# A change to a kernel

A Trainium2 kernel in raw Bass. Each change is traced through the code before it is run; then its result is given, and at the end why.

## The inputs

From the reference program:

~~~python
kernel_name = 'mk_gps_d1_gnn_r8_88f187'
~~~

The reference program's inputs, by name, type and shape:

~~~text
x: float32 [12500, 256]
src: int32 [212500]
dst: int32 [212500]
L0_gnn_weight: float32 [512, 256]
L0_gnn_bias: float32 [256]
L0_mix_Wqkv: float32 [1536, 256]
L0_mix_Wout: float32 [256, 512]
L0_mix_bout: float32 [256]
L0_ffn_W_gat: float32 [256, 16]
L0_ffn_att_src: float32 [4, 4]
L0_ffn_att_dst: float32 [4, 4]
L0_ffn_b_gat: float32 [16]
L0_ffn_ln_gamma: float32 [16]
L0_ffn_ln_beta: float32 [16]
L0_ffn_W1: float32 [4, 256, 512]
L0_ffn_b1: float32 [4, 512]
L0_ffn_W2: float32 [4, 512, 256]
L0_ffn_b2: float32 [4, 256]
L0_ffn_edge_index: int32 [2, 131072]
~~~

## The kernel

This version passes the check below. Parts that the changes do not touch are left out, as marked.

~~~python
import concourse.bass as bass
from concourse import mybir
from contextlib import ExitStack
f32 = mybir.dt.float32
i32 = mybir.dt.int32
bf16 = mybir.dt.bfloat16
ALU = mybir.AluOpType
ACT = mybir.ActivationFunctionType
AX = mybir.AxisListType
N, D = 12500, 256
NP = 125
NT = N // NP
NG = NT // 4
P = 128
EG = 212500
EF = 131072
GC = 1664
GJ = GC // P
FC = EF // P
HEADS, DH = 8, 64
INNER = HEADS * DH
NE = 4
RH = 4
ROW = 28
REC = 24
FAR = 16000.0
NEG = -1.0e30
MAGIC = 12582912.0
EPS = 1e-5
GU = 16
HU = GU // 2
SPANS = GC // GU
QUAD = 4
ID_BITS = 14
ID_MASK = (1 << ID_BITS) - 1
KEY_ONE = 1 << 30
AD_ROWS = EF + N + (P - NP) * NT
RES_ROWS = EF + 1 + P
LEVELS = 17
LANE_LEVELS = 10
W = 64
NB = FC // W
NBUF = 3
YR = 8
AR = 4
FT = 20
FG = NT // FT
NS = 2 * SPANS
MIX_AT = NT + 3
HISTS = FC // 8
POST_AT = 2 * SPANS + 4 - NT
SPANS_AT = SPANS - NT // 2
PLACES_AT = HISTS + 4
LN_TILES = -(-N // P)
LB = 14
LN_FIRST, LN_STEP = 28, 12
LN_BATCHES = LN_TILES // LB
LN_LEFT = N - (LN_TILES - 1) * P
def walk(eng, last, stages):
    on = lambda s: tuple(begin <= s - lag < end for lag, begin, end, _ in stages)
    def half(s, i):
        for works, (lag, _, _, emit) in zip(on(s), stages):
            if works:
                k = s - lag
                emit(k + i * 4, k // 2 + i * 2, k % 2, k // 2 % 2)
# ... lines 66 to 79 left out
def wait_after(eng, sem, value):
    if not (isinstance(value, int) and value <= 0):
        eng.wait_ge(sem, value)
def repeat(eng, count, body):
    with eng.If(count > 0):
        with eng.Fori(0, count) as i:
            body(i)
def to_all(row):
    return row.broadcast_to([P, row.shape[1]])
def along(a, n):
    return a.rearrange("p (m o) -> p m o", o=1).broadcast_to([a.shape[0], a.shape[1], n])
def row_of(a, n):
    return a.rearrange("(o f) -> o f", o=1).broadcast_to([NP, n])
def swaps_before(level):
    if level <= LANE_LEVELS:
        return 0
    home = LANE_LEVELS * (LANE_LEVELS + 1) // 2
    return home + sum(2 + (m - LANE_LEVELS) + LANE_LEVELS for m in range(LANE_LEVELS + 1, level))
def unit_after(b):
    t = int((b + 1) * 5.65) + 3
    return t if t % 4 < 2 else t + 4 - t % 4
def build(nc, x, src, dst, gnn_w, gnn_b, wqkv, wkv_t, wout_t, bout, w_gat, att_src, att_dst,
          b_gat, ln_g, ln_b, w1, b1, w2, b2, fedge, out):
    ctx = ExitStack()
    with ctx:
        sb = lambda name, shape, dt=f32: ctx.enter_context(nc.sbuf_tensor(name, shape, dt))
        pb = lambda name, shape, dt=f32: ctx.enter_context(nc.psum_tensor(name, shape, dt))
        sem = lambda name: ctx.enter_context(nc.semaphore(name))
        dram = lambda name, shape, dt=f32: nc.dram_tensor(name, shape, dt, kind="Internal").ap()
# ... lines 109 to 122 left out
        iota_j = sb("iota_j", [P, P])
# ... lines 124 to 130 left out
        wkv = arena[:, 4096:6144].rearrange("p (k f) -> p k f", k=2)
# ... lines 132 to 151 left out
        PS = [pb(f"PS{k}", [P, 512]) for k in range(8)]
        graph = ExitStack()
        gb = lambda name, shape, dt=f32: graph.enter_context(nc.sbuf_tensor(name, shape, dt))
# ... lines 155 to 167 left out
        flat = setup.enter_context(nc.sbuf_tensor("flat", [P, 18176], f32))[:]
        at = [0]
        def take(cols, dt=f32):
            v = flat[:, at[0]:at[0] + cols]
            at[0] += cols
            assert at[0] <= 18176
            return v if dt == f32 else v.bitcast(dt)
# ... lines 175 to 194 left out
        with nc.Block() as block:
            @block.sync
            def _(sp):
                FULL = EG // (P * P) * P * P
# ... lines 199 to 203 left out
                for t_i, a in ((gd_i, dst), (gs_i, src)):
                    sp.dma_start(t_i[:, 0:GJ - 1, :], a[0:FULL].rearrange("(j p e) -> p j e", p=P, e=P)).then_inc(s_gd, 16)
                    sp.dma_start(t_i[0:rows, GJ - 1, :], a[FULL:FULL + rows * P].rearrange("(p e) -> p e", e=P)).then_inc(s_gd, 16)
                    sp.dma_start(t_i[rows:rows + 1, GJ - 1, 0:left - rows * P],
                                 a[FULL + rows * P:EG].rearrange("(p e) -> p e", p=1)).then_inc(s_gd, 16)
                sp.dma_start(wkv, wkv_t.rearrange("(k p) f -> p k f", p=P)).then_inc(s_w, 16)
                sp.dma_start(wq, wqkv[0:INNER, :].rearrange("(k p) f -> p k f", p=P)).then_inc(s_w, 16)
                sp.dma_start(wo, wout_t.rearrange("(k p) f -> p k f", p=P)).then_inc(s_w, 16)
                sp.dma_start(wg[:], gnn_w.rearrange("(k p) f -> p k f", p=P)).then_inc(s_w, 16)
# ... lines 213 to 224 left out
            def _(pool):
                nc.gpsimd.memset(wide[:], 0.0)
                nc.gpsimd.memset(above[:], 1.0)
                nc.gpsimd.memset(ones[:], 1.0)
                nc.gpsimd.iota(iota_j[:], [[1, P]], base=0, channel_multiplier=0, allow_small_or_imprecise_dtypes=True)
                nc.gpsimd.iota(iota_p[:], [[0, 1]], base=0, channel_multiplier=1, allow_small_or_imprecise_dtypes=True)
                nc.gpsimd.iota(neg_first[:], [[-NP, NT]], base=0, channel_multiplier=0, allow_small_or_imprecise_dtypes=True)
# ... lines 232 to 239 left out
            def _(dve):
# ... lines 241 to 245 left out
                def copy_out(first, last):
                    for k in range(first, last):
                        _, to, n = turned[k]
                        dve.wait_ge(s_tr, k + 1)
                        v.tensor_copy(to, PS[k % 2][:, 0:n * P]).then_inc(s_trc, 1)
                dve.wait_ge(s_gd, 96)
                v.tensor_copy(g_f, gd_i)
# ... lines 253 to 282 left out
                def no_less(n, f):
                    f(hold[:, holds[0]:holds[0] + n])
                    holds[0] += n
# ... lines 286 to 302 left out
                dve.wait_ge(s_w, 9 * 16)
                heads = wkv.rearrange("p k (h e) -> p (k h) e", e=DH)
                v.tensor_reduce(small[:, 0:32], heads, AX.X, ALU.add)
                v.drain()
                v.tensor_scalar(small[:, 0:32], small[:, 0:32], 1.0 / DH, None, ALU.mult)
                v.drain()
                v.tensor_tensor(heads, heads, along(small[:, 0:32], DH), ALU.subtract)
                v.tensor_tensor(bias_x[:], bias_x[:], bout_b[:], ALU.add)
                v.drain()
# ... lines 312 to 319 left out
            def _(pe):
                pe.wait_ge(s_const, 2)
                pe.wait_ge(s_gf, 1)
                for k, (of, _, n) in enumerate(turned):
                    if k >= 2:
                        pe.wait_ge(s_trc, k - 1)
                    for q in range(n):
                        last = nc.tensor.transpose(PS[k % 2][:, q * P:(q + 1) * P], of[:, q, :], ident)
                    last.then_inc(s_tr, 1)
        setup.close()
        with ExitStack() as stage, nc.Block() as block:
            one = lambda name, shape, dt=f32: stage.enter_context(nc.sbuf_tensor(name, shape, dt))
            ev = lambda name: stage.enter_context(nc.semaphore(name))
# ... lines 333 to 342 left out
            AGAIN = PS[2]
# ... lines 344 to 351 left out
            def ln_rows(a, b):
                m = LB - (b == LN_BATCHES - 1)
                parts = [(a[b * LB * P:(b * LB + m) * P, :].rearrange("(j p) d -> p j d", p=P), x_all[:, b * LB:b * LB + m, :])]
                if m < LB:
                    parts.append((a[N - LN_LEFT:N, :], x_all[0:LN_LEFT, LN_TILES - 1, :]))
                return parts
            TR = PS[0:2]
# ... lines 359 to 368 left out
            def chunks_again(eng):
                return eng.value_load(gplan[0:1, SPANS:SPANS + 1], min_val=0, max_val=GC)
            def if_any(eng, count, body):
                with eng.If(count > 0):
                    body(count)
# ... lines 374 to 384 left out
                def add_again(count):
                    pool.wait_ge(s_xs, (LN_BATCHES + 1) * 16)
                    with pool.Fori(0, count) as c:
                        pool.wait_ge(s_ai, c * 16 + 16)
                        pool.sem_inc(s_gate, 1)
                        pool.indirect_dma_start(out=again_row[:, 0:D], out_offset=None, in_=xn_rows,
                                                in_offset=bass.IndirectOffsetOnAxis(ap=again_i[:, 0:1], axis=0)).then_inc(s_ar, 16)
# ... lines 392 to 408 left out
                def add_again(count):
                    with sp.Fori(0, count) as c:
                        sp.wait_ge(s_af, c + 1)
                        sp.dma_start(again_i[:], gsrc[:, bass.ds(c, 1)]).then_inc(s_ai, 16)
                    sp.wait_ge(s_af, GC + 1)
                    sp.dma_start(sum_rows[N + P:2 * N + P, :].rearrange("(t p) c -> p t c", p=NP), all_sums).then_inc(s_as, 16)
                    sp.wait_ge(s_as, 16)
                if_any(sp, chunks_again(sp), add_again)
            @block.vector
            def _(dve):
# ... lines 419 to 432 left out
                def exchange(k, bit):
                    pairs = lambda a: a.rearrange("p (a two s) -> p a two s", two=2, s=1 << bit)
                    of, to = pairs(keys[k % 2]), pairs(keys[(k + 1) % 2])
                    v.tensor_tensor(to[:, :, 0, :], of[:, :, 0, :], of[:, :, 1, :], ALU.min)
                    last = v.tensor_tensor(to[:, :, 1, :], of[:, :, 0, :], of[:, :, 1, :], ALU.max)
                    calls[0] += 1
                    return last
                def first_norm():
                    b = calls[1]
                    if b < LN_BATCHES and calls[0] >= LN_FIRST + LN_STEP * b:
                        dve.wait_ge(s_sd, b + 1)
                        v.reciprocal(rs[:, of_batch(b)], sd[:, of_batch(b)]).then_inc(s_rs, 1)
                        calls[1] += 1
                def turn(k, trip):
                    dve.wait_ge(s_ps, 2 * trip + 1)
                    v.tensor_copy(keys[(k + 1) % 2][:, 0:512], TR[0][:, :])
                    dve.wait_ge(s_ps, 2 * trip + 2)
                    v.tensor_copy(keys[(k + 1) % 2][:, 512:1024], TR[1][:, :])
                    v.drain()
# ... lines 452 to 499 left out
                v.tensor_scalar(lane[:, 0:1], node[:, FC - 1:FC], 1.0, None, ALU.add).then_inc(s_nl, 1)
                v.tensor_tensor(keep[:, 1:FC], node[:, 1:FC], node[:, 0:FC - 1], ALU.is_equal)
                v.memset(keep[:, 0:1], 0.0)
                v.tensor_scalar(free, node, node[:, 0:1], None, ALU.is_equal)
                v.drain()
                v.tensor_scalar(gap[:], keep[:], 1.0, -NEG, ALU.subtract, ALU.mult)
# ... lines 506 to 508 left out
                v.drain()
                v.tensor_tensor(lane[:, 3:4], lane[:, 2:3], node[:, 0:1], ALU.is_equal)
                v.tensor_scalar(lane[:, 4:5], lane[:, 1:2], float(FC), None, ALU.is_equal)
                v.scalar_tensor_tensor(out=lane[:, 5:6], in0=iota_p[:], scalar=float(FC), in1=lane[:, 1:2], op0=ALU.mult, op1=ALU.add)
                v.drain()
                v.tensor_tensor(lane[:, 4:5], lane[:, 4:5], lane[:, 3:4], ALU.mult)
                def add_again(count):
# ... lines 516 to 520 left out
                    with dve.Fori(0, count) as c:
                        with dve.Fori(0, NT) as t:
                            v.tensor_scalar(again_rel[:], gdst[:, bass.ds(c, 1)], neg_first[:, bass.ds(t, 1)], None, ALU.add)
                            v.drain()
                            v.tensor_scalar(again_oh[:], iota_j[:, 0:NP], again_rel[:], None, ALU.is_equal).then_inc(s_ao, 1)
                            dve.wait_ge(s_ap, c * NT + t + 1)
                            this = all_sums[:, bass.ds(t, 1), :].rearrange("p o c -> p (o c)")
# ... lines 528 to 532 left out
            def _(act):
                a = nc.scalar.activation
                for b in range(LN_BATCHES):
                    act.wait_ge(s_xa[b], 16 if b < LN_BATCHES - 1 else 32)
                    for j in range(b * LB, (b + 1) * LB):
                        a(off[:, j - b * LB, :], x_all[:, j, :], ACT.Copy, scale=-1.0 / D, accum_out=nm[:, j:j + 1])
                    act.drain()
                    for j in range(b * LB, (b + 1) * LB):
                        a(off[:, j - b * LB, :], x_all[:, j, :], ACT.Square, bias=nm[:, j:j + 1], accum_out=vs[:, j:j + 1])
                    act.drain()
                    a(sd[:, of_batch(b)], vs[:, of_batch(b)], ACT.Sqrt, bias=eps_c[:], scale=1.0 / D).then_inc(s_sd, 1)
# ... lines 544 to 558 left out
                def add_again(count):
                    with pe.Fori(0, count) as c:
                        with pe.Fori(0, NT) as t:
                            pe.wait_ge(s_ar, c * 16 + 16)
                            pe.wait_ge(s_ao, c * NT + t + 1)
                            nc.tensor.matmul(AGAIN[0:NP, 0:D + 1], again_oh[:], again_row[:], start=True, stop=True).then_inc(s_ap, 1)
                if_any(pe, chunks_again(pe), add_again)
        with ExitStack() as stage, nc.Block() as block:
            one = lambda name, shape, dt=f32: stage.enter_context(nc.sbuf_tensor(name, shape, dt))
            two = lambda name, shape, dt=f32: [one(f"{name}{u}", shape, dt) for u in range(2)]
            ev = lambda name: stage.enter_context(nc.semaphore(name))
            ring = lambda name, shape, dt=f32: [[one(f"{name}{w}{h}", shape, dt) for h in range(2)] for w in range(2)]
            rows, oh = ring("rows", [P, HU, D + 1]), ring("oh", [P, HU, P])
            rel = [one(f"rel{h}", [P, HU]) for h in range(2)]
            at_first, kept = two("at_first", [P, 1]), two("kept", [P, D + 1])
            m_in, rdeg = two("m_in", [NP, D + 1]), one("rdeg", [NP, 1])
            x_n, x_t = two("x_n", [NP, D]), two("x_t", [P, 2 * NP])
            k_sb, v_sb, sq = two("k_sb", [NP, INNER]), two("v_sb", [NP, INNER]), one("sq", [NP, 2, INNER])
            ss, rr = two("ss", [NP, 16]), two("rr", [NP, 8])
            dt_sb = one("dt_sb", [P, 4, P])
            u_sb = one("u_sb", [P, 4, D])
            cnt_s, upto, none = one("cnt_s", [NT, NP]), one("upto", [NT, NP]), one("none", [NT, NP])
            from_s, last_s, some, spare = (one(n, [NT, NP]) for n in ("from_s", "last_s", "some", "spare"))
            s_t, p_t, x_in = two("s_t", [P, 2 * NP]), two("p_t", [P, 2 * NP]), two("x_in", [NP, D])
            ssq, rstd = two("ssq", [NP, 1]), two("rstd", [NP, 1])
            gsq = one("gsq", [NP, D])
            x1, x2, x2_t = two("x1", [P, D]), two("x2", [NP, D]), two("x2_t", [P, 2 * NP])
            st6, mv, rt = two("st6", [NP, 6]), two("mv", [NP, 2]), two("rt", [NP, ROW])
            nothing = one("nothing", [P, REC])
            SUM, XT, CNT, DT, KP, VP = PS[0], PS[1], PS[2], PS[3], PS[4:6], PS[6:8]
            UP, MP = PS[4:6], PS[6]
            ST, GM, X2, H = PS[1], PS[4:6], PS[6], PS[7]
            s_ini = ev("s_ini")
            s_sp = ev("s_sp")
            s_ohr, s_used = [ev(f"s_ohr{h}") for h in range(2)], [ev(f"s_used{h}") for h in range(2)]
            s_rows = [[ev(f"s_rows{w}{q}") for q in range(GU // QUAD)] for w in range(2)]
            s_kept = ev("s_kept")
            s_ms = ev("s_ms")
            s_mean = ev("s_mean")
            s_ml = [ev(f"s_ml{u}") for u in range(2)]
            s_xl = [ev(f"s_xl{u}") for u in range(2)]
            s_turn = ev("s_turn")
            s_turnc = ev("s_turnc")
            s_ts = [ev(f"s_ts{u}") for u in range(2)]
            s_kv = ev("s_kv")
            s_sq = ev("s_sq")
            s_ss = ev("s_ss")
            s_kc = ev("s_kc")
            s_rt = ev("s_rt")
            s_vn = ev("s_vn")
            s_dt = ev("s_dt")
# ... lines 610 to 633 left out
            def _(sp):
# ... lines 635 to 638 left out
                def load(j, _, u, w):
                    sp.wait_ge(s_turn, j + 1)
                    sp.dma_start(x_n[u][:], xn_rows[bass.ds(j * NP, NP), :]).then_inc(s_xl[u], 16)
                def store_turned(j, _, u, w):
                    sp.wait_ge(s_turnc, j + 2)
                    sp.dma_start(xn_turned[bass.ds(j, 1), :, :].rearrange("o p c -> p (o c)"), x_t[u][:]).then_inc(s_ts[u], 16)
                def load_second(_, t, u, w):
                    sp.wait_ge(s_mixd, 4)
                    for e in range(NE):
                        sp.dma_start(w2_sb[:, e, :, :], w2[e].rearrange("(k p) f -> p k f", p=P)).then_inc(s_w2, 16)
                def load_first(_, t, u, w):
                    sp.wait_ge(s_ohm, 2 + 2 * HISTS)
                    for e in range(NE):
                        sp.dma_start(w1_sb[:, :, e, :], w1[e].rearrange("(k p) f -> p k f", p=P)).then_inc(s_w1, 16)
                def store_sums(s, g, h, w):
                    if h == 0:
                        sp.wait_ge(s_kept, g + 2)
                        wait_after(sp, s_ms, g * 16)
                        node = sp.value_load(gplan[0:1, bass.ds(g, 1)], min_val=0, max_val=N - 1)
                        sp.dma_start(sum_rows[bass.ds(node, P), :], kept[w][:]).then_inc(s_ms, 16)
                def load_sums(j, t, u, w):
                    sp.wait_ge(s_ms, (t + (SPANS_AT + u)) * 16)
                    wait_after(sp, s_st, j - 1)
                    sp.dma_start(m_in[u][:], sum_rows[bass.ds(base + j * NP, NP), :]).then_inc(s_ml[u], 16)
                def load_post(j, _, u, w):
                    sp.wait_ge(s_x2, j + 1)
                    if isinstance(j, int) and j < 2:
                        sp.wait_ge(s_ts[u], 16 * NT // 2)
                    sp.dma_start(x_in[u][:], x[bass.ds(j * NP, NP), :]).then_inc(s_pl[u], 16)
                    sp.dma_start(p_t[u][:], xn_turned[bass.ds(j, 1), :, :].rearrange("o p c -> p (o c)")).then_inc(s_pl[u], 16)
                def store_x1(j, _, u, w):
                    sp.wait_ge(s_x2, j + 3)
                    sp.dma_start(x1_rows[bass.ds(j, 1), :, :].rearrange("o p c -> p (o c)"), x1[u][:]).then_inc(s_x1s[u], 16)
                def store_x2(j, _, u, w):
                    sp.wait_ge(s_x2c, j + 2)
                    sp.dma_start(x2_turned[bass.ds(j, 1), :, :].rearrange("o p c -> p (o c)"), x2_t[u][:]).then_inc(s_x2s[u], 16)
                def store_rt(j, _, u, w):
                    sp.wait_ge(s_hc, j + 2)
                    sp.dma_start(route_rows[bass.ds(j * NP, NP), :], rt[u][:]).then_inc(s_rts[u], 16)
# ... lines 678 to 689 left out
            def _(pool):
                nc.gpsimd.iota(spare[:], [[1, NP]], base=EF, channel_multiplier=NP, allow_small_or_imprecise_dtypes=True).then_inc(s_sp, 1)
                for s in range(NS):
                    g, h, w = s // 2, s % 2, s // 2 % 2
                    pool.wait_ge(s_used[h], g + 1)
                    for q in range(HU):
                        pool.indirect_dma_start(out=rows[w][h][:, q, 0:D], out_offset=None, in_=xn_rows,
                                                in_offset=bass.IndirectOffsetOnAxis(ap=gsrc[:, s * HU + q:s * HU + q + 1], axis=0)
                                                ).then_inc(s_rows[w][(h * HU + q) // QUAD], 16)
                for t in range(NT):
                    pool.wait_ge(s_hc, t + 2)
                    pool.indirect_dma_start(out=ad_rows, out_offset=bass.IndirectOffsetOnAxis(ap=start_i[:, t:t + 1], axis=0),
                                            in_=ad_all[:, t, :], in_offset=None).then_inc(s_ads, 16)
            @block.vector
            def _(dve):
                v = nc.vector
                for h in range(2):
                    for w in range(2):
                        v.memset(rows[w][h][:, :, D:D + 1], 1.0)
                    v.memset(x1[h][:], 0.0)
                    v.memset(rt[h][:], 1.0)
                v.memset(nothing[:, 0:20], 0.0)
                v.memset(nothing[:, 20:REC], NEG)
                v.memset(ad_all[:], 0.0)
                v.memset(dt_sb[:], 0.0)
                v.memset(none[:], 0.0)
                v.drain()
                for w in range(2):
                    v.memset(kept[w][:], 0.0)
                v.drain()
                dve.sem_inc(s_ini, 1)
                dve.sem_inc(s_vn, 2)
                dve.sem_inc(s_x1, 1)
                dve.sem_inc(s_x2, 2)
                dve.sem_inc(s_hc, 1)
                def one_hot(s, g, h, w):
                    v.drain()
                    v.tensor_scalar(rel[h][:], gdst[:, bass.ds(s * HU, HU)], neg_node[:, bass.ds(g, 1)], None, ALU.add)
                    v.drain()
                    dve.wait_ge(s_used[h], g + 1)
                    if h == 0:
                        v.tensor_tensor(at_first[w][:], step[:, bass.ds(g, 1)], iota_p[:], ALU.is_equal)
                    for q in range(HU):
                        last = v.tensor_scalar(oh[w][h][:, q, :], iota_j[:], rel[h][:, q:q + 1], None, ALU.is_equal)
                    last.then_inc(s_ohr[h], 1)
                def mean(j, _, u, w):
                    dve.wait_ge(s_ml[u], (j - u) * 8 + 16)
                    v.tensor_scalar(rdeg[:], m_in[u][:, D:D + 1], 1.0, None, ALU.max)
                    v.drain()
                    v.reciprocal(rdeg[:], rdeg[:])
                    v.drain()
                    v.tensor_scalar(m_in[u][:, 0:D], m_in[u][:, 0:D], rdeg[:], None, ALU.mult).then_inc(s_mean, 1)
                def spread(j, _, u, w):
                    dve.wait_ge(s_sq, j + 1)
                    v.tensor_reduce(ss[u][:], sq[:].rearrange("p s (h e) -> p (s h) e", e=DH), AX.X, ALU.add).then_inc(s_ss, 1)
                def values(j, _, u, w):
                    dve.wait_ge(s_rt, j + 1)
                    v.reciprocal(ss[u][:], ss[u][:])
                    v.drain()
                    v.tensor_tensor(rr[u][:], ss[u][:, 0:8], ss[u][:, 8:16], ALU.mult)
                    v.drain()
                    dve.wait_ge(s_dt, j + 1)
                    v.tensor_tensor(v_sb[u][:].rearrange("p (h e) -> p h e", e=DH),
                                    VP[u][0:NP, :].rearrange("p (h e) -> p h e", e=DH), along(rr[u][:], DH),
                                    ALU.mult).then_inc(s_vn, 1)
                def hist(i, _, u, w):
                    for h in range(2):
                        dve.wait_ge(s_ohm, i * 2 + (h + 1))
                        for to, of, n in ((oh_hi, hi_e, NT), (oh_lo, lo_e, NP)):
                            last = v.tensor_tensor(to[:, 4 * h:4 * h + 4, :],
                                                   iota_j[:, 0:n].rearrange("p (o n) -> p o n", o=1).broadcast_to([P, 4, n]),
                                                   along(of[:, bass.ds(i * 8 + 4 * h, 4)], n), ALU.is_equal)
                        last.then_inc(s_oh, 1)
                def mixed(_, t, u, w):
                    dve.wait_ge(s_mixp, 1)
                    for lo in (0, DH):
                        last = v.tensor_scalar(dt_sb[lo:lo + DH, :, lo:lo + DH],
                                               DT[lo:lo + DH, :].rearrange("p (q d) -> p q d", q=4)[:, :, lo:lo + DH],
                                               1.0 / N, None, ALU.mult)
                    last.then_inc(s_mixd, 1)
                    for q in range(2):
                        dve.wait_ge(s_mixp, q + 2)
                        v.tensor_copy(u_sb[:, 2 * q:2 * q + 2, :], UP[q][:, :].rearrange("p (q f) -> p q f", q=2)).then_inc(s_mixd, 1)
                    dve.wait_ge(s_mixp, 4)
                    v.tensor_copy(mix[:], MP[:, :].rearrange("p (k f) -> p k f", k=2)).then_inc(s_mixd, 1)
                def places(_, t, u, w):
                    dve.wait_ge(s_plp, 1)
                    v.tensor_copy(cnt_s[:], CNT[0:NT, 0:NP])
                    v.drain()
                    v.tensor_tensor_scan(out=upto[:], data0=cnt_s[:], data1=none[:], initial=0.0, op0=ALU.add, op1=ALU.add).then_inc(s_pld, 1)
# ... lines 780 to 783 left out
                    dve.wait_ge(s_plp, 2)
                    v.tensor_copy(small[0:NT, 32:33], CNT[0:NT, 511:512])
                    v.drain()
                    v.tensor_scalar(from_s[:], from_s[:], small[0:NT, 32:33], None, ALU.add)
# ... lines 788 to 796 left out
                    dve.wait_ge(s_plp, 3)
                    v.tensor_copy(start_i[0:NP, :], CNT[0:NP, P:P + NT])
                    v.tensor_copy(end_i[0:NP, :], CNT[0:NP, P + NT:P + 2 * NT])
                def residual(j, _, u, w):
                    dve.wait_ge(s_nrm, j + 1)
                    dve.wait_ge(s_pl[u], (j - u) * 16 + 32)
                    wait_after(dve, s_x1s[u], (j - u) * 8)
                    G, MX = GM[u][0:NP, 0:D], GM[u][0:NP, D:2 * D]
# ... lines 805 to 816 left out
                def second_norm(j, _, u, w):
                    dve.wait_ge(s_std, j + 1)
                    v.reciprocal(rstd[u][:], rstd[u][:])
                    v.drain()
                    v.tensor_scalar(x2[u][:], x1[u][0:NP, :], mv[u][:, 0:1], rstd[u][:], ALU.subtract, ALU.mult).then_inc(s_x2, 1)
                def router_row(j, _, u, w):
                    dve.wait_ge(s_h, j + 1)
                    wait_after(dve, s_rts[u], (j - u) * 8)
                    v.tensor_copy(rt[u][:, 0:20].rearrange("p (h e) -> p h e", e=5)[:, :, 0:4],
                                  H[0:NP, 0:16].rearrange("p (h e) -> p h e", e=4))
                    v.tensor_copy(ad_all[0:NP, bass.ds(j, 1), :].rearrange("p o h -> p (o h)"), H[0:NP, 20:24])
                    v.tensor_copy(rt[u][:, 20:ROW], H[0:NP, 16:24]).then_inc(s_hc, 1)
# ... lines 829 to 834 left out
            def _(act):
                a = nc.scalar.activation
                act.sem_inc(s_turnc, 1)
                act.sem_inc(s_kept, 1)
                act.sem_inc(s_stc, 1)
                act.sem_inc(s_x2c, 1)
                def turn_copy(j, _, u, w):
                    act.wait_ge(s_turn, j + 3)
                    wait_after(act, s_ts[u], (j - u) * 8)
                    a(x_t[u][:], XT[:, 0:2 * NP], ACT.Copy).then_inc(s_turnc, 1)
                def keep_sums(s, g, h, w):
                    if h:
                        act.wait_ge(s_used[1], g + 3)
                        wait_after(act, s_ms, (g - 1) * 16)
                        a(kept[w][:], SUM[:, 0:D + 1], ACT.Copy).then_inc(s_kept, 1)
                def squares(j, _, u, w):
                    act.wait_ge(s_kv, j + 1)
                    wait_after(act, s_ss, j)
                    a(sq[:, 0, :], KP[u][0:NP, :], ACT.Square)
                    a(sq[:, 1, :], VP[u][0:NP, :], ACT.Square).then_inc(s_sq, 1)
                    act.wait_ge(s_dt, j + 1)
                    a(k_sb[u][:], KP[u][0:NP, :], ACT.Copy).then_inc(s_kc, 1)
                def roots(j, _, u, w):
                    act.wait_ge(s_ss, j + 1)
                    a(ss[u][:], ss[u][:], ACT.Sqrt, bias=eps_c[0:NP, :], scale=1.0 / DH).then_inc(s_rt, 1)
                def turn_mean(j, _, u, w):
                    act.wait_ge(s_st, j + 1)
                    a(s_t[u][:], ST[:, 0:2 * NP], ACT.Copy).then_inc(s_stc, 1)
                def norms(j, _, u, w):
                    act.wait_ge(s_lin, j + 1)
                    a(gsq[:], GM[u][0:NP, 0:D], ACT.Square, accum_out=ssq[u][:])
                    act.drain()
                    a(ssq[u][:], ssq[u][:], ACT.Sqrt).then_inc(s_nrm, 1)
                def std(j, _, u, w):
                    act.wait_ge(s_x1, j + 2)
                    a(rstd[u][:], mv[u][:, 1:2], ACT.Sqrt, bias=eps_c[0:NP, :]).then_inc(s_std, 1)
                def turn_x2(j, _, u, w):
                    act.wait_ge(s_x2p, j + 1)
                    wait_after(act, s_x2s[u], (j - u) * 8)
                    a(x2_t[u][:], X2[:, 0:2 * NP], ACT.Copy).then_inc(s_x2c, 1)
                walk(act, POST_AT + NT + 7, [
                    (1, 0, NS, keep_sums), (3, 0, NT, roots), (2, 0, NT, squares), (1, 0, NT, turn_copy),
                    (POST_AT + 2, 0, NT, norms), (POST_AT + 3, 0, NT, std), (POST_AT + 1, 0, NT, turn_mean), (POST_AT + 4, 0, NT, turn_x2)])
            @block.tensor
            def _(pe):
                mm = nc.tensor.matmul
                zero = lambda to, m, n, **kw: mm(to, zeros_b[:, 0:m], zeros_b[:, 0:n], **kw)
                zero(CNT[0:NT, 0:NP], NT, NP, start=True, stop=False)
                zero(DT[:, :], P, 512, start=True, stop=False)
                pe.sem_inc(s_turn, 2)
                pe.sem_inc(s_ohm, 2)
# ... lines 886 to 888 left out
                def sums(s, g, h, w):
                    if h == 0:
                        pe.wait_ge(s_kept, g + 1)
                    pe.wait_ge(s_ohr[h], g + 1)
                    for q in range(HU):
                        if q % QUAD == 0:
                            pe.wait_ge(s_rows[w][(h * HU + q) // QUAD], (g - w) * 8 * QUAD + 16 * QUAD)
                        last = mm(SUM[:, 0:D + 1], oh[w][h][:, q, :], rows[w][h][:, q, :], start=h == 0 and q == 0, stop=h == 1 and q == HU - 1)
                    if h == 0:
                        last = mm(SUM[0:1, 0:D + 1], at_first[w][:], kept[1 - w][:], start=False, stop=False)
                    last.then_inc(s_used[h], 1)
                def turn(j, _, u, w):
                    pe.wait_ge(s_xl[u], (j - u) * 8 + 16)
                    pe.wait_ge(s_turnc, j + 1)
                    for k in range(2):
                        last = nc.tensor.transpose(XT[:, k * NP:(k + 1) * NP], x_n[u][:, k * P:(k + 1) * P], ident[0:NP, 0:NP])
                    last.then_inc(s_turn, 1)
                def keys_values(j, _, u, w):
                    pe.wait_ge(s_turnc, j + 2)
                    pe.wait_ge(s_vn, j + 1)
                    wait_after(pe, s_kc, j - 1)
                    for k in range(2):
                        mm(KP[u][0:NP, :], x_t[u][:, k * NP:(k + 1) * NP], wkv[:, k, 0:INNER], start=k == 0, stop=k == 1)
                    for k in range(2):
                        last = mm(VP[u][0:NP, :], x_t[u][:, k * NP:(k + 1) * NP], wkv[:, k, INNER:2 * INNER],
                                  start=k == 0, stop=k == 1)
                    last.then_inc(s_kv, 1)
                def outer(j, _, u, w):
                    pe.wait_ge(s_kc, j + 1)
                    pe.wait_ge(s_vn, j + 3)
                    for q in range(4):
                        last = mm(DT[:, q * P:(q + 1) * P], v_sb[u][:, q * P:(q + 1) * P], k_sb[u][:, q * P:(q + 1) * P],
                                  start=False, stop=False)
                    last.then_inc(s_dt, 1)
                def count_nodes(i, _, u, w):
                    for h in range(2):
                        pe.wait_ge(s_oh, i * 2 + (h + 1))
                        for q in range(4 * h, 4 * h + 4):
                            last = mm(CNT[0:NT, 0:NP], oh_hi[:, q, :], oh_lo[:, q, :], start=False, stop=False)
                        last.then_inc(s_ohm, 1)
                def mixed(_, t, u, w):
                    zero(DT[:, :], P, 512, start=False, stop=True).then_inc(s_mixp, 1)
                    pe.wait_ge(s_mixd, 1)
                    for q in range(4):
                        last = mm(UP[q // 2][:, (q % 2) * D:(q % 2 + 1) * D], dt_sb[:, q, :], wo[:, q, :], start=True, stop=True)
                        if q % 2:
                            last.then_inc(s_mixp, 1)
                    pe.wait_ge(s_mixd, 3)
                    for k in range(2):
                        for q in range(4):
                            last = mm(MP[:, k * D:(k + 1) * D], wq[:, q, k * P:(k + 1) * P], u_sb[:, q, :], start=q == 0, stop=q == 3)
                    last.then_inc(s_mixp, 1)
                    pe.wait_ge(s_mixd, 4)
                def places(_, t, u, w):
                    zero(CNT[0:NT, 0:NP], NT, NP, start=False, stop=True).then_inc(s_plp, 1)
                    pe.wait_ge(s_pld, 1)
                    mm(CNT[0:NT, 511:512], above[0:NT, 0:NT], upto[:, NP - 1:NP], start=True, stop=True).then_inc(s_plp, 1)
                    pe.wait_ge(s_pld, 2)
                    nc.tensor.transpose(CNT[0:NP, P:P + NT], from_s[:], ident[0:NT, 0:NT])
                    nc.tensor.transpose(CNT[0:NP, P + NT:P + 2 * NT], last_s[:], ident[0:NT, 0:NT]).then_inc(s_plp, 1)
                def turn_mean(j, _, u, w):
                    pe.wait_ge(s_mean, j + 1)
                    pe.wait_ge(s_stc, j + 1)
                    for k in range(2):
                        last = nc.tensor.transpose(ST[:, k * NP:(k + 1) * NP], m_in[u][:, k * P:(k + 1) * P], ident[0:NP, 0:NP])
                    last.then_inc(s_st, 1)
                def linear(j, _, u, w):
                    G, MX = GM[u][0:NP, 0:D], GM[u][0:NP, D:2 * D]
                    pe.wait_ge(s_stc, j + 2)
                    pe.wait_ge(s_pl[u], (j - u) * 16 + 32)
                    wait_after(pe, s_x1, j)
                    for k in range(2):
                        xk = p_t[u][:, k * NP:(k + 1) * NP]
                        mm(G, xk, wg[:, k, :], start=k == 0, stop=False)
                        mm(G, s_t[u][:, k * NP:(k + 1) * NP], wg[:, 2 + k, :], start=False, stop=k == 1)
                    for k in range(2):
                        last = mm(MX, p_t[u][:, k * NP:(k + 1) * NP], mix[:, k, :], start=k == 0, stop=k == 1)
                    last.then_inc(s_lin, 1)
                def turn_x2(j, _, u, w):
                    pe.wait_ge(s_x2, j + 3)
                    pe.wait_ge(s_x2c, j + 1)
                    for k in range(2):
                        last = nc.tensor.transpose(X2[:, k * NP:(k + 1) * NP], x2[u][:, k * P:(k + 1) * P], ident[0:NP, 0:NP])
                    last.then_inc(s_x2p, 1)
                def router(j, _, u, w):
                    pe.wait_ge(s_x2c, j + 2)
                    pe.wait_ge(s_hc, j + 1)
                    for k in range(2):
                        last = mm(H[0:NP, 0:24], x2_t[u][:, k * NP:(k + 1) * NP], wr[:, k, :], start=k == 0, stop=k == 1)
                    last.then_inc(s_h, 1)
                walk(pe, POST_AT + NT + 7, [
# ... lines 980 to 983 left out
        with ExitStack() as stage, nc.Block() as block:
            one = lambda name, shape, dt=f32: stage.enter_context(nc.sbuf_tensor(name, shape, dt))
            two = lambda name, shape, dt=f32: [one(f"{name}{u}", shape, dt) for u in range(2)]
            ev = lambda name: stage.enter_context(nc.semaphore(name))
# ... lines 988 to 1017 left out
            HP, Y = PS[0:4], (PS[4:6], PS[6:8])
# ... lines 1019 to 1060 left out
            LAST = unit_after(NB - 1)
# ... lines 1062 to 1067 left out
                def load_group(g):
                    u = g % 2
                    if g >= 2:
                        sp.wait_ge(s_hp, (g - 1) * 16)
                    for i in range(4):
                        sp.dma_start(x2g[u][:, :, i, :], x2_turned[4 * g + i].rearrange("p (k n) -> p k n", k=2)).then_inc(s_x2l[u], 16)
# ... lines 1074 to 1086 left out
                def final_loads(t):
                    q = t % YR
                    if t % FT == 0:
                        k = t // FT
                        if k >= 2:
                            sp.wait_ge(s_mrg, k - 1)
                        sp.dma_start(own[k % 2][:], route_rows[t * NP:(t + FT) * NP, :].rearrange("(t p) c -> p t c", p=NP)).then_inc(s_own, 16)
                    if t >= YR:
                        sp.wait_ge(s_acc, t - YR + 1)
                    sp.dma_start(y_in[q], y_rows[t]).then_inc(s_yl[q], 16)
                    sp.dma_start(x1_in[q], x1_rows[t]).then_inc(s_yl[q], 16)
# ... lines 1098 to 1140 left out
            def _(dve):
                v = nc.vector
                by_head = lambda a: a.rearrange("p c (h e) -> p c h e", e=5)
                def leaky(a):
                    v.scalar_tensor_tensor(out=a, in0=a, scalar=0.2, in1=a, op0=ALU.mult, op1=ALU.max)
                def start_ad():
                    dve.wait_ge(s_adl, 16)
                    dve.wait_ge(s_adf, 16)
                    v.tensor_copy(ad[:, 0:1, :], ad_first[:, 24:28].rearrange("p (o h) -> p o h", o=1))
                    v.drain()
                    for h in range(RH):
                        v.tensor_tensor_scan(out=ad[:, :, h], data0=keep[:], data1=ad[:, :, h], initial=0.0, op0=ALU.mult, op1=ALU.add)
                    for u in range(2):
                        v.memset(m_run[u][:, :, 0:1], NEG)
                    v.drain()
# ... lines 1156 to 1177 left out
                def records(b):
# ... lines 1179 to 1184 left out
                    v.tensor_tensor(dd[:, 1, :, :], dd[:, 1, :, :],
                                    keep[:, at_b].rearrange("p (o c) -> p o c", o=1).broadcast_to([P, RH, W]), ALU.mult)
                    for h in range(RH):
                        last = v.tensor_tensor(msg[:, :, 5 * h:5 * h + 5], of[:, :, 5 * h:5 * h + 5], along(dd[:, 0, h, :], 5), ALU.mult)
                    last.then_inc(s_nbf, 1)
                    v.drain()
# ... lines 1191 to 1193 left out
                    last.then_inc(s_rec, 1)
                h5 = lambda a: a.rearrange("p (h o) -> p h o", o=1).broadcast_to([P, RH, 5])
                def lane_ends():
                    at_end = rec[(NB - 1) % 2][:, W - 1:W, :]
# ... lines 1198 to 1201 left out
                    v.tensor_copy(ends[:, 2:3, :], at_end[:, :, 0:20])
                    v.tensor_copy(ends[:, 3, :], lane[:, 4:5].broadcast_to([P, 20])).then_inc(s_ends, 1)
                    v.tensor_scalar(lane[:, 5:6], lane[:, 5:6], 1.0, None, ALU.subtract)
                    v.tensor_scalar(lane[:, 6:7], iota_p[:], float(EF + 1), None, ALU.add)
# ... lines 1206 to 1233 left out
                def lane_sums():
                    dve.wait_ge(s_ende, 1)
                    v.tensor_tensor(dc[:, 0, :], dc[:, 0, :], endt[:, 2, :], ALU.mult)
                    v.tensor_tensor(dc[:, 1, :], dc[:, 1, :], endt[:, 3, :], ALU.mult)
                    v.drain()
                    v.tensor_tensor_scan(out=fx[:, 1:P + 1], data0=dc[:, 1, :], data1=dc[:, 0, :], initial=0.0, op0=ALU.mult, op1=ALU.add).then_inc(s_fx, 1)
                def first_maxima():
# ... lines 1241 to 1251 left out
                    v.drain()
                    v.tensor_tensor(z4[:], z4[:], ad_first[:, 24:28].rearrange("p (o h) -> p o h", o=1).broadcast_to([P, 3, RH]), ALU.add)
                    v.drain()
                    leaky(z4[:])
                    v.drain()
                    v.tensor_tensor(d4[:], z4[:, 0:2, :], z4[:, 2:3, :].broadcast_to([P, 2, RH]), ALU.subtract).then_inc(s_fixd, 1)
                def first_records():
                    dve.wait_ge(s_fixe, 1)
                    f5 = fix[:, 0:20].rearrange("p (h e) -> p h e", e=5)
                    c5 = back[:, 1, :].rearrange("p (h e) -> p h e", e=5)
                    v.tensor_tensor(f5, f5, h5(d4[:, 0, :]), ALU.mult)
                    v.tensor_tensor(c5, c5, h5(d4[:, 1, :]), ALU.mult)
                    v.drain()
                    v.tensor_tensor(fix[:, 0:20], fix[:, 0:20], back[:, 1, :], ALU.add).then_inc(s_fixed, 1)
                def weigh(k):
                    ow, rs = own[k % 2], res[k % 2][0:NP, :, :]
                    bc = lambda a: a[:].rearrange("p (o c) -> p o c", o=1).broadcast_to([NP, FT, 16])
                    dve.wait_ge(s_own, 16 * (k + 1))
                    dve.wait_ge(s_res[k % 2], 16 * FT * (k // 2 + 1))
# ... lines 1271 to 1282 left out
                    dve.wait_ge(s_rese, k + 1)
                    wide5 = lambda a: a.rearrange("p t (h o) -> p t h o", o=1).broadcast_to([NP, FT, RH, 5])
                    v.tensor_tensor(by_head(q5[:]), by_head(rs[:, :, 0:20]), wide5(df[:, 0, :, :]), ALU.mult)
                    v.tensor_tensor(by_head(q6[:]), by_head(ow[:, :, 0:20]), wide5(df[:, 1, :, :]), ALU.mult)
# ... lines 1287 to 1327 left out
                    v.tensor_tensor(eq[:].rearrange("p t e j -> p t (e j)"), eq[:].rearrange("p t e j -> p t (e j)"),
                                    first_e[:].rearrange("p (o e) j -> p o (e j)", o=1).broadcast_to([NP, FT, 16]), ALU.mult)
                    v.tensor_tensor(sx[:], sc[:], along(m4[:], 4), ALU.subtract).then_inc(s_sx, 1)
                    v.drain()
                    v.tensor_tensor(gt[:], gt[:], eq[:], ALU.add)
# ... lines 1333 to 1344 left out
                def combine(t):
                    q = t % YR
                    dve.wait_ge(s_yl[q], (t // YR + 1) * 32)
                    if t >= AR:
                        dve.wait_ge(s_out[t % AR], (t // AR) * 16)
                    for e in range(NE):
                        if e:
                            v.drain()
                        last = v.scalar_tensor_tensor(out=acc[t % AR][:], in0=y_in[q][0:NP, e * D:(e + 1) * D], scalar=gate[:, t, e:e + 1],
                                                      in1=acc[t % AR][:] if e else x1_in[q][0:NP, :], op0=ALU.mult, op1=ALU.add)
                    last.then_inc(s_acc, 1)
# ... lines 1356 to 1444 left out
_INS = ["x", "src", "dst", "L0_gnn_weight", "L0_gnn_bias", "L0_mix_Wqkv", "kv_turned", "out_turned", "L0_mix_bout",
        "L0_ffn_W_gat", "L0_ffn_att_src", "L0_ffn_att_dst", "L0_ffn_b_gat", "L0_ffn_ln_gamma", "L0_ffn_ln_beta",
        "L0_ffn_W1", "b1_cols", "L0_ffn_W2", "L0_ffn_b2", "L0_ffn_edge_index"]
def kernel(**inputs):
# ... lines 1449 to 1457 left out
    for name in _INS:
        a = np.ascontiguousarray(given[name])
        arrays[f"in_{name}"] = a
        args.append(nc.dram_tensor(f"in_{name}", a.shape, mybir.dt.from_np(a.dtype), kind="ExternalInput").ap())
    args.append(nc.dram_tensor("out", (N, D), f32, kind="ExternalOutput").ap())
# ... lines 1463 to 1466 left out
~~~

## The check

Each version is built for the chip and then run in the instruction-level simulator with its race detector on. The run must end, and the outputs must be finite and agree with the reference within bounds. A version can fail by a data race, a semaphore race, a deadlock, NaN or inf, wrong values, a read of memory that it has not written, or a refusal by the build. The simulator fills memory that was never written with NaN and refuses most reads of bytes that still belong to an earlier tile. The race detector takes semaphore waits and drains, with what follows from them, as order. Queue order serves between TensorE's matmuls and transposes, except in the row-tile case below; on another engine it does not order a compute instruction's write after an earlier compute instruction's read, whatever the distance. It also counts as data races, when nothing orders them, two engines on one PSUM bank and 32-partition quadrant, reads included; two matmuls from different row tiles of one tiling mode into one bank and quadrant; and two Pool instructions in which different Q7 cores both read or both write the same 16 partitions, the cores being counted from each operand's start partition. A wait on an engine's compute instruction covers its earlier compute instructions. Most reads of SBUF or PSUM bytes last written under another tensor's name are refused, padding included.

## Change 1, to the kernel above

~~~diff
--- before.py
+++ after.py
@@ -585,9 +585,10 @@
             x1, x2, x2_t = two("x1", [P, D]), two("x2", [NP, D]), two("x2_t", [P, 2 * NP])
             st6, mv, rt = two("st6", [NP, 6]), two("mv", [NP, 2]), two("rt", [NP, ROW])
             nothing = one("nothing", [P, REC])
-            SUM, XT, CNT, DT, KP, VP = PS[0], PS[1], PS[2], PS[3], PS[4:6], PS[6:8]
-            UP, MP = PS[4:6], PS[6]
-            ST, GM, X2, H = PS[1], PS[4:6], PS[6], PS[7]
+            SUM, XT, CNT, DT, KP, VP = PS[0], PS[1], PS[2], PS[3], PS[4], PS[6:8]
+            NUMBERS = PS[5][:, 0:P]
+            UP, MP = (PS[4], PS[7]), PS[6]
+            ST, GM, X2, H = PS[1], PS[3:5], PS[6], PS[7]
             s_ini = ev("s_ini")
             s_sp = ev("s_sp")
             s_ohr, s_used = [ev(f"s_ohr{h}") for h in range(2)], [ev(f"s_used{h}") for h in range(2)]
@@ -712,6 +713,7 @@
                 v.memset(nothing[:, 20:REC], NEG)
                 v.memset(ad_all[:], 0.0)
                 v.memset(dt_sb[:], 0.0)
+                v.tensor_copy(NUMBERS, iota_j[:])
                 v.memset(none[:], 0.0)
                 v.drain()
                 for w in range(2):
@@ -729,9 +731,8 @@
                     dve.wait_ge(s_used[h], g + 1)
                     if h == 0:
                         v.tensor_tensor(at_first[w][:], step[:, bass.ds(g, 1)], iota_p[:], ALU.is_equal)
-                    for q in range(HU):
-                        last = v.tensor_scalar(oh[w][h][:, q, :], iota_j[:], rel[h][:, q:q + 1], None, ALU.is_equal)
-                    last.then_inc(s_ohr[h], 1)
+                    v.tensor_tensor(oh[w][h][:], NUMBERS.rearrange("p (o n) -> p o n", o=1).broadcast_to([P, HU, P]),
+                                    along(rel[h][:], P), ALU.is_equal).then_inc(s_ohr[h], 1)
                 def mean(j, _, u, w):
                     dve.wait_ge(s_ml[u], (j - u) * 8 + 16)
                     v.tensor_scalar(rdeg[:], m_in[u][:, D:D + 1], 1.0, None, ALU.max)
@@ -757,7 +758,7 @@
                         dve.wait_ge(s_ohm, i * 2 + (h + 1))
                         for to, of, n in ((oh_hi, hi_e, NT), (oh_lo, lo_e, NP)):
                             last = v.tensor_tensor(to[:, 4 * h:4 * h + 4, :],
-                                                   iota_j[:, 0:n].rearrange("p (o n) -> p o n", o=1).broadcast_to([P, 4, n]),
+                                                   NUMBERS[:, 0:n].rearrange("p (o n) -> p o n", o=1).broadcast_to([P, 4, n]),
                                                    along(of[:, bass.ds(i * 8 + 4 * h, 4)], n), ALU.is_equal)
                         last.then_inc(s_oh, 1)
                 def mixed(_, t, u, w):
@@ -850,10 +851,10 @@
                 def squares(j, _, u, w):
                     act.wait_ge(s_kv, j + 1)
                     wait_after(act, s_ss, j)
-                    a(sq[:, 0, :], KP[u][0:NP, :], ACT.Square)
+                    a(sq[:, 0, :], KP[0:NP, :], ACT.Square)
                     a(sq[:, 1, :], VP[u][0:NP, :], ACT.Square).then_inc(s_sq, 1)
                     act.wait_ge(s_dt, j + 1)
-                    a(k_sb[u][:], KP[u][0:NP, :], ACT.Copy).then_inc(s_kc, 1)
+                    a(k_sb[u][:], KP[0:NP, :], ACT.Copy).then_inc(s_kc, 1)
                 def roots(j, _, u, w):
                     act.wait_ge(s_ss, j + 1)
                     a(ss[u][:], ss[u][:], ACT.Sqrt, bias=eps_c[0:NP, :], scale=1.0 / DH).then_inc(s_rt, 1)
@@ -906,9 +907,9 @@
                 def keys_values(j, _, u, w):
                     pe.wait_ge(s_turnc, j + 2)
                     pe.wait_ge(s_vn, j + 1)
-                    wait_after(pe, s_kc, j - 1)
+                    wait_after(pe, s_kc, j)
                     for k in range(2):
-                        mm(KP[u][0:NP, :], x_t[u][:, k * NP:(k + 1) * NP], wkv[:, k, 0:INNER], start=k == 0, stop=k == 1)
+                        mm(KP[0:NP, :], x_t[u][:, k * NP:(k + 1) * NP], wkv[:, k, 0:INNER], start=k == 0, stop=k == 1)
                     for k in range(2):
                         last = mm(VP[u][0:NP, :], x_t[u][:, k * NP:(k + 1) * NP], wkv[:, k, INNER:2 * INNER],
                                   start=k == 0, stop=k == 1)
~~~

### Trace

1. The hunks in order.
- Banks: `KP` becomes the single bank PS[4]. `NUMBERS` is new at `PS[5][:, 0:P]`. `UP[1]` moves from PS[5] to PS[7]. `GM` moves from PS[4], PS[5] to PS[3], PS[4].
- VectorE prologue: adds `v.tensor_copy(NUMBERS, iota_j[:])`.
- `one_hot`: eight `tensor_scalar` become one `tensor_tensor` on `NUMBERS` and `rel[h]` into `oh[w][h]`, carrying `s_ohr[h]`.
- `hist`: the first input becomes `NUMBERS[:, 0:n]`.
- `squares`: both ScalarE reads of `KP[u]` become reads of `KP`.
- `keys_values`: the wait on `s_kc` goes from `j - 1` to `j`, and the key matmuls write `KP`.

2. Constants. NT = 100, SPANS = 1664/16 = 104, NS = 208, HU = 8, FC = 1024, HISTS = 128, MIX_AT = 103, POST_AT = 208 + 4 - 100 = 112. The stage lists of VectorE and TensorE, and part of `walk`, are left out.

3. Is `NUMBERS` written before it is read, and is the write legal? The copy writes fp32 [128, 128], 512 bytes per partition, at the start of bank 5. The Trainium skill, page "PSUM — Partial Sum Buffer", allows VectorE writes of 4-byte dtypes. The source `iota_j` is filled by the GpSimd iota of the first block, two blocks earlier. After the copy come `v.memset(none[:], 0.0)`, on other bytes, and `v.drain()`. Every `one_hot` and `hist` follows that drain. The bytes are written and read under the one tensor `PS5`.

4. Does anything else touch bank 5 while `NUMBERS` is alive? `one_hot` runs for 208 steps and `hist` for 128, both past steps 103 and 112. The old users were `KP[1]`, `UP[1]` and `GM[1]`. The new table is SUM 0, XT and ST 1, CNT 2, DT and GM[0] 3, KP, UP[0] and GM[1] 4, VP[0], MP and X2 6, VP[1], UP[1] and H 7. Bank 5 is left to VectorE alone in the printed lines of this block. The printed lines of the earlier blocks use PS[0:3] only. The order across block ends, and the later reuse as `Y`, lie in lines and builder behaviour not printed.

5. The new `one_hot` operands. The output is [128, 8, 128]. The first input is `NUMBERS` broadcast to [128, 8, 128], a zero step on a middle dim with partitions on dim 0. The second, `along(rel[h][:], P)`, is [128, 8, 128]. Element (p, q, n) is n == rel[p, q], the value the old loop formed. The same PSUM page limits a VectorE instruction to one tensor input from PSUM; `rel` is in SBUF, so the count is one.

6. Order around that instruction. `rel[h]` is written, then `v.drain()`, then read. The next write of `rel[h]` stands behind the `v.drain()` that opens `one_hot`. The removed loop held no wait. `dve.wait_ge(s_used[h], g + 1)` still guards the overwrite of `oh[w][h]`. `s_ohr[h]` still rises once per call: 1 at g = 0, 52 at g = 51, 104 at g = 103, matching `pe.wait_ge(s_ohr[h], g + 1)`. The `at_first[w]` write precedes the incrementing instruction, and a wait on that instruction covers the earlier one.

7. `hist`. n is 100 or 125, both within the 128 written columns. The shapes are [128, 4, n] as before, and only the first input changes memory. The declarations of `hi_e` and `lo_e` are left out; no PSUM bank in the printed table carries those names.

8. Single `KP`: can the key matmuls of tile j hit ScalarE's reads of tile j - 1? `s_kc` has no printed preset, and `outer(j)` waits for `j + 1`, which fits a start at 0. It rises on the `k_sb` copy, the last read of `KP` in `squares`. j = 0: no wait and no earlier reader. j = 1: `s_kc >= 1`, copy 0 complete, covering the Square before it. j = 50 needs 50, copy 49. j = 99 needs 99, copy 98. In the other direction `act.wait_ge(s_kv, j + 1)` holds the reads until the value matmul completes, and the PSUM page states that matmuls complete in program order. Both directions are ordered. `s_kc` has one incrementing engine and the waits name exact counts.

9. Can the tighter wait deadlock? ScalarE's list runs `squares` at lag 2 before `turn_copy` at lag 1. At step s it emits `squares(s - 2)` and then `turn_copy(s - 1)`, so `squares(j - 1)` precedes `turn_copy(j)` on the queue. `keys_values(j)` already has `pe.wait_ge(s_turnc, j + 2)`; with the preset of 1 this means `turn_copy(j)` has completed. For j = 1: step 2 emits `squares(0)`, then `turn_copy(1)`, which brings `s_turnc` to 3. For j = 99: step 100 emits `squares(98)`, then `turn_copy(99)`, reaching 101. The copy that `s_kc >= j` asks for is thus already behind an existing wait, and no new edge enters the wait graph.

10. `UP[1]` on PS[7], shared with `VP[1]`. The last readers are `squares(99)` on ScalarE and `values(99)` on VectorE, u = 1. `outer(99)` waits `s_kc >= 100` and `s_vn >= 102`; with the preset of 2 that is `values(99)` complete. TensorE's `mixed` closes `DT` with `stop=True`, so it stands after the last `outer`, and it inherits both waits. `UP[0]` on PS[4] is covered by the same `s_kc >= 100`.

11. Inside `mixed`. q = 0, 1 write bank 4 and q = 2, 3 write bank 7, each with `start=True, stop=True`, so cleared bits lose no data. VectorE reads bank 4 after `s_mixp >= 2` while TensorE writes bank 7, a different bank. It reads bank 7 after `s_mixp >= 3`. `MP` in bank 6 is written after `s_mixd >= 3`. `H` in bank 7 is first written by `router(0)`, beyond step 112 and behind `pe.wait_ge(s_mixd, 4)`.

12. `GM[0]` on PS[3], shared with `DT`. The VectorE reads of `DT` raise `s_mixd` to 1. `linear` reads `mix`, which exists only after `mixed`, and so follows `pe.wait_ge(s_mixd, 4)`. No `outer` follows. `G` opens with `start=k == 0`, which clears the bits that `DT` left on all four quadrants for 125 partitions. `MX` opens only after `G` has its four matmuls. `GM[1]` on PS[4] follows the `UP[0]` copy through the same wait. Reuse by parity keeps `wait_after(pe, s_x1, j)`: with preset 1, j = 2 needs residual 0, and j = 99 needs residual 97. `norms` and `residual` stay separated by `s_nrm`; the body of `residual` is partly left out and reaches the banks through `G, MX`.

13. Weighing. No fault was found in the printed lines. No space is added, the new operands are legal, and the values of the one-hot tables are unchanged. The riskiest new access is the key matmul into the single `KP` bank, closed by `wait_after(pe, s_kc, j)`, with the deadlock question closed by the order of ScalarE's stage list. Next is `GM[0]` over `DT`, closed by `pe.wait_ge(s_mixd, 4)`. What remains open is an unprinted use of PS[5] and the unprinted lags. The version is expected to pass.

Verdict before the run: it passes the check (chance of passing: 88 in 100).

### Result

The version passed the check. It also gave the right result on a Trainium2 chip.

## Why change 1 passed

A near version failed with a data race:

~~~text
PsumBankConflict: PSUM bank conflict (core 0): PE WRITE(PS1) and the earlier DVE READ(PS1) both use PSUM bank 1, partitions 0-31, and nothing orders them: the earlier instruction is DVE instruction #468 and engine PE is only synchronized with DVE instructions through #462.
Prior Instruction I-8370 : DVE TensorTensor out=[dt.bfloat16@oh_lo_set+500:[[1000, 128], [1, 500]]] in=[dt.float32@PS1_set+256:[[512, 128], [0, 4], [1, 125]], dt.float32@arena_set+1036:[[8192, 128], [1, 4], [0, 125]]] op=AluOpType.is_equal  update:S[s_oh]++1
[cut]
~~~

From that version to this one:

~~~diff
--- before.py
+++ after.py
@@ -586,8 +586,8 @@
             st6, mv, rt = two("st6", [NP, 6]), two("mv", [NP, 2]), two("rt", [NP, ROW])
             nothing = one("nothing", [P, REC])
-            SUM, XT, CNT, DT, KP, VP = PS[0], PS[1], PS[2], PS[3], PS[4:6], PS[6:8]
-            UP, MP = PS[4:6], PS[6]
-            ST, GM, X2, H = PS[1], PS[4:6], PS[6], PS[7]
-            NUMBERS = PS[1][:, 2 * P:3 * P]
+            SUM, XT, CNT, DT, KP, VP = PS[0], PS[1], PS[2], PS[3], PS[4], PS[6:8]
+            NUMBERS = PS[5][:, 0:P]
+            UP, MP = (PS[4], PS[7]), PS[6]
+            ST, GM, X2, H = PS[1], PS[3:5], PS[6], PS[7]
             s_ini = ev("s_ini")
             s_sp = ev("s_sp")
@@ -852,8 +852,8 @@
                     act.wait_ge(s_kv, j + 1)
                     wait_after(act, s_ss, j)
-                    a(sq[:, 0, :], KP[u][0:NP, :], ACT.Square)
+                    a(sq[:, 0, :], KP[0:NP, :], ACT.Square)
                     a(sq[:, 1, :], VP[u][0:NP, :], ACT.Square).then_inc(s_sq, 1)
                     act.wait_ge(s_dt, j + 1)
-                    a(k_sb[u][:], KP[u][0:NP, :], ACT.Copy).then_inc(s_kc, 1)
+                    a(k_sb[u][:], KP[0:NP, :], ACT.Copy).then_inc(s_kc, 1)
                 def roots(j, _, u, w):
                     act.wait_ge(s_ss, j + 1)
@@ -908,7 +908,7 @@
                     pe.wait_ge(s_turnc, j + 2)
                     pe.wait_ge(s_vn, j + 1)
-                    wait_after(pe, s_kc, j - 1)
+                    wait_after(pe, s_kc, j)
                     for k in range(2):
-                        mm(KP[u][0:NP, :], x_t[u][:, k * NP:(k + 1) * NP], wkv[:, k, 0:INNER], start=k == 0, stop=k == 1)
+                        mm(KP[0:NP, :], x_t[u][:, k * NP:(k + 1) * NP], wkv[:, k, 0:INNER], start=k == 0, stop=k == 1)
                     for k in range(2):
                         last = mm(VP[u][0:NP, :], x_t[u][:, k * NP:(k + 1) * NP], wkv[:, k, INNER:2 * INNER],
~~~

The place most open to a fault was the home of `NUMBERS`, which VectorE reads in every `one_hot` and `hist` while TensorE and ScalarE work on other PSUM tensors. The rule comes from the check and from the Trainium skill, page "PSUM — Partial Sum Buffer": two engines may not touch one bank and 32-partition quadrant without order, even at disjoint columns.

The near version had `NUMBERS = PS[1][:, 2 * P:3 * P]`, columns 256 to 383 of the bank where `XT` and `ST` use columns 0 to 249. The message shows I-8370, the `is_equal` of `hist` into `oh_lo`, reading `PS1_set+256` over 125 columns. The TensorE write is not named; the printed TensorE writes to that bank in this block are the transposes of `turn` and `turn_mean`, and neither function waits on `s_oh`, which `hist` raises. TensorE was synchronized through #462 and the read was #468. That version on a chip: not run; the page reports a collision error for such pairs.

Here `NUMBERS = PS[5][:, 0:P]` has a bank to itself, because `KP`, `UP[1]` and `GM[1]` were moved off PS[5]. The price is one `KP` bank. `wait_after(pe, s_kc, j)` holds the key matmuls of tile j until the `k_sb` copy of tile j - 1 has completed.

The trace in hindsight. Step 4 decided it: the bank table leaves PS[5] to VectorE alone. Step 13 ranked the single `KP` first and left an unprinted use of PS[5] as an open doubt; the near version failed on the bank it gave `NUMBERS`, PS[1].

Steps 4, 9, 10, 11 and 12 rested on left-out lines: the stage lists of VectorE and TensorE, the emitting part of `walk`, and the body of `residual`. The pass settles these doubts and the unprinted use of PS[5]. The message shows the second input of `hist` in `arena_set`, not in a `PS` tensor, which fits step 7.

To carry over. When a constant that VectorE reads throughout a block is moved into PSUM, list every tensor of that bank for the whole time it is read, since free columns in a bank that TensorE writes give no separation. When a double-buffered PSUM tensor is cut to one bank to make room, recount the writer's wait against the last read of the previous trip.
